# GNN + top-2 expert FFN kernel: ordering of the FFN constant loads on the SP queue against the attention buffers whose SBUF they reuse

A Trainium2 kernel in raw Bass, reviewed for correctness before it was run.

## The reference

~~~python
import numpy as np
import jax
import jax.numpy as jnp
def _softmax(x, axis=-1):
    return jax.nn.softmax(x, axis=axis)
def _gelu(x):
    return jax.nn.gelu(x, approximate=True)
def _silu(x):
    return jax.nn.silu(x)
def _sigmoid(x):
    return jax.nn.sigmoid(x)
def _layernorm(x, axis=-1, eps=1e-05):
    m = jnp.mean(x, axis=axis, keepdims=True)
    v = jnp.var(x, axis=axis, keepdims=True)
    return (x - m) / jnp.sqrt(v + eps)
def _scatter_add(tgt, idx, src, axis=0):
    return tgt.at[idx].add(src)
def _segment_sum(src, seg, n):
    return jax.ops.segment_sum(src, seg, n)
kernel_name = 'mk_gnn_ffn_d1_gnn_r8_d09e81'
def setup_inputs(seed: int=0):
    np.random.seed(seed)
    _w = jnp.asarray
    def _rec_inputs():
        import jax
        import jax.numpy as jnp
        _gk = jax.random.key(seed)
        x = -0.0005963 + 1.001 * jax.random.normal(jax.random.fold_in(_gk, 1), (384, 1024), jnp.float32)
        src = jax.random.randint(jax.random.fold_in(_gk, 2), (6144,), 0, 384, jnp.int32)
        dst = jnp.minimum((384 * jax.random.uniform(jax.random.fold_in(_gk, 3), (6144,)) ** 2.0).astype(jnp.int32), 3071)
        _o = jnp.argsort(dst, stable=True)
        src = src[_o]
        dst = dst[_o]
        edge_type_5 = jax.random.randint(jax.random.fold_in(_gk, 12), (6144,), 0, 5, jnp.int32)
        return (x, src, dst, edge_type_5)
    x, src, dst, edge_type_5 = _rec_inputs()
    def _L0_gnn_setup():
        import jax, jax.numpy as jnp
        import numpy as np
        N = 384
        E = 12288
        IN_F = 1024
        OUT_F = 1024
        H = 16
        D = OUT_F // H
        NUM_ETYPES = 4
        def _build_mask(edge_index, edge_type, edge_type_weights, dtype):
            src, dst = (edge_index[0], edge_index[1])
            w = jax.nn.softplus(edge_type_weights)
            mask = jnp.full((N, N), -jnp.inf, dtype=dtype)
            mask = mask.at[src, dst].set(w[edge_type - 1])
            diag = jnp.diagonal(mask)
            idx = jnp.arange(N)
            mask = mask.at[idx, idx].set(jnp.where(jnp.isneginf(diag), w[3], diag))
            return mask
        key = jax.random.key(seed)
        ks = jax.random.split(key, 20)
        p = lambda k, shape: jax.random.normal(k, shape, dtype=jnp.float32) * 0.02
        return {'x': jax.random.normal(ks[0], (N, IN_F), dtype=jnp.float32), 'edge_index': jax.random.randint(ks[1], (2, E), 0, N), 'edge_type': jax.random.randint(ks[2], (E,), 1, NUM_ETYPES + 1), 'edge_type_weights': jnp.ones((NUM_ETYPES,), jnp.float32) + 0.1 * jax.random.normal(ks[3], (NUM_ETYPES,), dtype=jnp.float32), 'wq': p(ks[4], (OUT_F, IN_F)), 'bq': p(ks[5], (OUT_F,)), 'wk': p(ks[6], (OUT_F, IN_F)), 'bk': p(ks[7], (OUT_F,)), 'wv': p(ks[8], (OUT_F, IN_F)), 'bv': p(ks[9], (OUT_F,)), 'wiq': p(ks[10], (OUT_F, OUT_F)), 'biq': p(ks[11], (OUT_F,)), 'wik': p(ks[12], (OUT_F, OUT_F)), 'bik': p(ks[13], (OUT_F,)), 'wiv': p(ks[14], (OUT_F, OUT_F)), 'biv': p(ks[15], (OUT_F,)), 'wo': p(ks[16], (OUT_F, OUT_F)), 'bo': p(ks[17], (OUT_F,))}
    _L0_gnn_all = _L0_gnn_setup()
    _L0_gnn_in = {k: v for k, v in _L0_gnn_all.items() if k in ('edge_type_weights', 'wq', 'bq', 'wk', 'bk', 'wv', 'bv', 'wiq', 'biq', 'wik', 'bik', 'wiv', 'biv', 'wo', 'bo')}
    del _L0_gnn_all
    def _L0_ffn_setup():
        import jax, jax.numpy as jnp
        import numpy as np
        D, H, E, K = (1024, 512, 8, 2)
        B, T = (2, 256)
        def _layernorm(x, g, b, eps=1e-05):
            mu = jnp.mean(x, axis=-1, keepdims=True)
            var = jnp.mean(jnp.square(x - mu), axis=-1, keepdims=True)
            return (x - mu) * jax.lax.rsqrt(var + eps) * g + b
        def _expert(x, g, b, W1, b1, W2, b2, Wo, bo):
            x = _layernorm(x, g, b)
            x1 = x @ W1 + b1
            x2 = jnp.clip(x @ W2 + b2, -20.0, 20.0)
            hidden = jnp.clip(x1 * (x2 * jax.nn.sigmoid(x2)), -10000.0, 10000.0)
            return jnp.clip(hidden @ Wo + bo, -10000.0, 10000.0)
        key = jax.random.key(seed)
        ks = jax.random.split(key, 6)
        s = 0.02
        return {'x': jax.random.normal(ks[0], (B, T, D), jnp.float32), 'ln_g': jnp.ones((D,), jnp.float32), 'ln_b': jnp.zeros((D,), jnp.float32), 'router_w': jax.random.normal(ks[1], (D, E), jnp.float32) * s, 'eg': jnp.ones((E, D), jnp.float32), 'eb': jnp.zeros((E, D), jnp.float32), 'W1': jax.random.normal(ks[2], (E, D, H), jnp.float32) * s, 'b1': jnp.zeros((E, H), jnp.float32), 'W2': jax.random.normal(ks[3], (E, D, H), jnp.float32) * s, 'b2': jnp.zeros((E, H), jnp.float32), 'Wo': jax.random.normal(ks[4], (E, H, D), jnp.float32) * s, 'bo': jnp.zeros((E, D), jnp.float32)}
    _L0_ffn_all = _L0_ffn_setup()
    _L0_ffn_in = {k: v for k, v in _L0_ffn_all.items() if k in ('ln_g', 'ln_b', 'router_w', 'eg', 'eb', 'W1', 'b1', 'W2', 'b2', 'Wo', 'bo')}
    del _L0_ffn_all
    return {'x': x, 'src': src, 'dst': dst, 'edge_type_5': edge_type_5, 'L0_gnn_edge_type_weights': _L0_gnn_in['edge_type_weights'], 'L0_gnn_wq': _L0_gnn_in['wq'], 'L0_gnn_bq': _L0_gnn_in['bq'], 'L0_gnn_wk': _L0_gnn_in['wk'], 'L0_gnn_bk': _L0_gnn_in['bk'], 'L0_gnn_wv': _L0_gnn_in['wv'], 'L0_gnn_bv': _L0_gnn_in['bv'], 'L0_gnn_wiq': _L0_gnn_in['wiq'], 'L0_gnn_biq': _L0_gnn_in['biq'], 'L0_gnn_wik': _L0_gnn_in['wik'], 'L0_gnn_bik': _L0_gnn_in['bik'], 'L0_gnn_wiv': _L0_gnn_in['wiv'], 'L0_gnn_biv': _L0_gnn_in['biv'], 'L0_gnn_wo': _L0_gnn_in['wo'], 'L0_gnn_bo': _L0_gnn_in['bo'], 'L0_ffn_ln_g': _L0_ffn_in['ln_g'], 'L0_ffn_ln_b': _L0_ffn_in['ln_b'], 'L0_ffn_router_w': _L0_ffn_in['router_w'], 'L0_ffn_eg': _L0_ffn_in['eg'], 'L0_ffn_eb': _L0_ffn_in['eb'], 'L0_ffn_W1': _L0_ffn_in['W1'], 'L0_ffn_b1': _L0_ffn_in['b1'], 'L0_ffn_W2': _L0_ffn_in['W2'], 'L0_ffn_b2': _L0_ffn_in['b2'], 'L0_ffn_Wo': _L0_ffn_in['Wo'], 'L0_ffn_bo': _L0_ffn_in['bo']}
def reference(x, src, dst, edge_type_5, L0_gnn_edge_type_weights, L0_gnn_wq, L0_gnn_bq, L0_gnn_wk, L0_gnn_bk, L0_gnn_wv, L0_gnn_bv, L0_gnn_wiq, L0_gnn_biq, L0_gnn_wik, L0_gnn_bik, L0_gnn_wiv, L0_gnn_biv, L0_gnn_wo, L0_gnn_bo, L0_ffn_ln_g, L0_ffn_ln_b, L0_ffn_router_w, L0_ffn_eg, L0_ffn_eb, L0_ffn_W1, L0_ffn_b1, L0_ffn_W2, L0_ffn_b2, L0_ffn_Wo, L0_ffn_bo):
    import jax
    import jax.numpy as jnp
    def _L0_gnn_ref(x, edge_index, edge_type, edge_type_weights, wq, bq, wk, bk, wv, bv, wiq, biq, wik, bik, wiv, biv, wo, bo):
        import jax, jax.numpy as jnp
        import numpy as np
        N = 384
        E = 12288
        IN_F = 1024
        OUT_F = 1024
        H = 16
        D = OUT_F // H
        NUM_ETYPES = 4
        def _build_mask(edge_index, edge_type, edge_type_weights, dtype):
            src, dst = (edge_index[0], edge_index[1])
            w = jax.nn.softplus(edge_type_weights)
            mask = jnp.full((N, N), -jnp.inf, dtype=dtype)
            mask = mask.at[src, dst].set(w[edge_type - 1])
            diag = jnp.diagonal(mask)
            idx = jnp.arange(N)
            mask = mask.at[idx, idx].set(jnp.where(jnp.isneginf(diag), w[3], diag))
            return mask
        q = x @ wq.T + bq
        k = x @ wk.T + bk
        v = x @ wv.T + bv
        q2 = (q @ wiq.T + biq).reshape(N, H, D).transpose(1, 0, 2)
        k2 = (k @ wik.T + bik).reshape(N, H, D).transpose(1, 0, 2)
        v2 = (v @ wiv.T + biv).reshape(N, H, D).transpose(1, 0, 2)
        mask = _build_mask(edge_index, edge_type, edge_type_weights, x.dtype)
        scale = 1.0 / np.sqrt(D).astype(np.float32)
        scores = jnp.einsum('hnd,hmd->hnm', q2, k2) * scale + mask[None]
        attn = jax.nn.softmax(scores, axis=-1)
        out = jnp.einsum('hnm,hmd->hnd', attn, v2)
        out = out.transpose(1, 0, 2).reshape(N, OUT_F)
        return out @ wo.T + bo
    def _L0_ffn_ref(x, ln_g, ln_b, router_w, eg, eb, W1, b1, W2, b2, Wo, bo):
        import jax, jax.numpy as jnp
        import numpy as np
        D, H, E, K = (1024, 512, 8, 2)
        B, T = (2, 256)
        def _layernorm(x, g, b, eps=1e-05):
            mu = jnp.mean(x, axis=-1, keepdims=True)
            var = jnp.mean(jnp.square(x - mu), axis=-1, keepdims=True)
            return (x - mu) * jax.lax.rsqrt(var + eps) * g + b
        def _expert(x, g, b, W1, b1, W2, b2, Wo, bo):
            x = _layernorm(x, g, b)
            x1 = x @ W1 + b1
            x2 = jnp.clip(x @ W2 + b2, -20.0, 20.0)
            hidden = jnp.clip(x1 * (x2 * jax.nn.sigmoid(x2)), -10000.0, 10000.0)
            return jnp.clip(hidden @ Wo + bo, -10000.0, 10000.0)
        Bb, Tt, Dd = x.shape
        xf = _layernorm(x.reshape(-1, Dd), ln_g, ln_b)
        N = xf.shape[0]
        logits = xf @ router_w
        scores, idx = jax.lax.top_k(logits, K)
        gate = jax.nn.softmax(scores, axis=-1)
        gates_e = jnp.zeros((N, E), xf.dtype).at[jnp.arange(N)[:, None], idx].add(gate)
        def body(acc, p):
            gcol, g, b, w1, bb1, w2, bb2, wo, bbo = p
            return (acc + gcol[:, None] * _expert(xf, g, b, w1, bb1, w2, bb2, wo, bbo), None)
        out, _ = jax.lax.scan(body, jnp.zeros_like(xf), (gates_e.T, eg, eb, W1, b1, W2, b2, Wo, bo))
        return out.reshape(Bb, Tt, Dd)
    edge_index = jnp.stack([src, dst])
    x = x + _L0_gnn_ref(_layernorm(x, axis=-1), edge_index, edge_type_5, L0_gnn_edge_type_weights, L0_gnn_wq, L0_gnn_bq, L0_gnn_wk, L0_gnn_bk, L0_gnn_wv, L0_gnn_bv, L0_gnn_wiq, L0_gnn_biq, L0_gnn_wik, L0_gnn_bik, L0_gnn_wiv, L0_gnn_biv, L0_gnn_wo, L0_gnn_bo)
    x = x + _L0_ffn_ref(_layernorm(x, axis=-1)[None], L0_ffn_ln_g, L0_ffn_ln_b, L0_ffn_router_w, L0_ffn_eg, L0_ffn_eb, L0_ffn_W1, L0_ffn_b1, L0_ffn_W2, L0_ffn_b2, L0_ffn_Wo, L0_ffn_bo)[0]
    return x
_drawn_inputs = setup_inputs
def setup_inputs(seed=0):
    import zlib
    import numpy as np
    out = dict(_drawn_inputs(seed))
    spreads = {'L0_ffn_ln_g': (1.0, 0.2),
     'L0_ffn_ln_b': (0.0, 0.1),
     'L0_ffn_eg': (1.0, 0.6),
     'L0_ffn_eb': (0.0, 0.702),
     'L0_ffn_b1': (0.0, 0.646),
     'L0_ffn_b2': (0.0, 0.625),
     'L0_ffn_bo': (0.0, 0.1)}
    factors = {'L0_gnn_edge_type_weights': 6.319,
     'L0_gnn_wq': 4.013,
     'L0_gnn_bq': 8.0,
     'L0_gnn_wk': 4.129,
     'L0_gnn_bk': 8.0,
     'L0_gnn_bv': 6.33,
     'L0_gnn_wiq': 4.087,
     'L0_gnn_biq': 8.0,
     'L0_gnn_wik': 4.203,
     'L0_gnn_bik': 8.0,
     'L0_gnn_biv': 3.586}
    for name, (base, spread) in spreads.items():
        noise = np.random.default_rng([zlib.crc32(name.encode()), seed]).standard_normal(out[name].shape)
        drawn = base * np.exp(spread * noise) if base else spread * noise
        out[name] = jnp.asarray(drawn.astype(out[name].dtype))
    for name, factor in factors.items():
        out[name] = (out[name] * factor).astype(out[name].dtype)
    return out
~~~

## The kernel before

This version failed with a data race:

~~~text
RaceCondition: Single-core race (core 0)
WRITE(rws) without proper synchronization with prior op WRITE(at_lo) which is DVE instruction #347, but this WRITE is only synchronized with DVE instructions through #332. The current op is SDMA packets on HWDGE queue of SP (qSPDynamicHW) engines 0,1,2,3,4,5,6,7,8,9,10,11,12,13,14,15 (#40 on engine 0).
Prior Instruction I-2177 : DVE TensorTensor wait:S[at_hi_done]>=41 out=[dt.float32r@at_lo_set+1536:[[2304, 128], [1, 384]]] in=[dt.float32@ps_set+2048:[[4096, 128], [1, 384]], dt.float32@at_hi_set+1536:[[2304, 128], [1, 384]]] op=AluOpType.subtract  update:S[at_lo_done]++1
Current Instruction I-121 :  SP DMACopy out=[dt.float32@rws_set:[[64, 128], [1, 64]]] in=[dt.float32@in_rw_set:[[64, 128], [1, 64]]] queue=qSPDynamicHW mode=Copy oob_is_err=True cce_op=AluOpType.bypass single_packet=False ant_dge_precooked=True  update:S[ffn_in]+=16
~~~

Parts that the change does not touch are left out, as marked.

~~~python
from contextlib import ExitStack, contextmanager
import numpy as np
import concourse.bass as bass
from concourse import mybir
from concourse.alu_op_type import AluOpType as ALU
F32 = mybir.dt.float32
F32R = mybir.dt.float32r
F16 = mybir.dt.float16
I32 = mybir.dt.int32
U32 = mybir.dt.uint32
ACT = mybir.ActivationFunctionType
AX = mybir.AxisListType.X
P = 128
N = 384
NT = N // P
D = 1024
KT = D // P
HEADS = 16
HD = D // HEADS
EDGES = 6144
EG = EDGES // P
NE = 8
HF = 512
HT = HF // P
EPS = 1e-5
NEG = -1e30
BIG = 3.0e38
CK = 4
CW = 512
CE = CK * CW
GNN_CHUNKS = 7 * 4
EXP_CHUNKS = 6
CAP = P
WARM_UP = 24
WIN = 2
PIECE = 12
# ... lines 37 to 44 left out
EXPERT_ORDER = expert_order()
CHUNKS = GNN_CHUNKS + len(EXPERT_ORDER)
RAWS = 7
OUT_LAST = GNN_CHUNKS - 1
LNB_FREE = OUT_LAST + 8
XF_FREE = LNB_FREE + 1
UP_LAST = CHUNKS - 5
SLOT = [c % 3 for c in range(OUT_LAST)] + [4] + [(3, 0, 1, 2, 4)[j % 5] for j in range(len(EXPERT_ORDER))]
RAW = [c % 3 if c < OUT_LAST else (c - OUT_LAST) % 5 if c < LNB_FREE else (5, 6, 3, 4, 0, 1, 2)[(c - LNB_FREE) % RAWS] for c in range(CHUNKS)]
FIRST = GNN_CHUNKS + 5
LAST = (NE - 2, NE - 1)
# ... lines 56 to 61 left out
def gnn_ffn(nc, x, src, dst, ety, srcb, dstb, ew, wg, bcols, bo, lng, lnb, lnbc_in, rw, egc, ebc, wf, b1, b2, be, out):
    ctx = ExitStack()
    with ctx:
        def sem(name):
            return ctx.enter_context(nc.semaphore(name))
        def psum(name, shape, dt=F32):
            return ctx.enter_context(nc.psum_tensor(name, shape, dt))
        def sb(stack, name, shape, dt):
            return stack.enter_context(nc.sbuf_tensor(name, shape, dt))
        raw = sb(ctx, "raw", [P, 3, CE], F32)
        hi = [sb(ctx, f"hi{s}", [P, CE], F32R) for s in range(3)]
        lo = [sb(ctx, f"lo{s}", [P, CE], F32R) for s in range(3)]
        ident = sb(ctx, "ident", [P, P], F32)
        small = sb(ctx, "small", [P, 70], F32)
        gbias = sb(ctx, "gbias", [P, 6, KT], F32)
        gnn = ExitStack()
        with gnn:
            xt_hi = sb(gnn, "xt_hi", [P, KT, N], F32R)
            xt_lo = sb(gnn, "xt_lo", [P, KT, N], F32R)
            t_hi = sb(gnn, "t_hi", [P, KT, N], F32R)
            t_lo = sb(gnn, "t_lo", [P, KT, N], F32R)
            v_hi = sb(gnn, "v_hi", [P, NT, D], F32R)
            v_lo = sb(gnn, "v_lo", [P, NT, D], F32R)
            mask8 = sb(gnn, "mask8", [P, NT, N], F32)
            with ExitStack() as early:
                xin = sb(early, "xin", [P, NT, D], F32)
                src_i = sb(early, "src_i", [P, 2, PIECE * P], I32)
                dst_i = sb(early, "dst_i", [P, 2, PIECE * P], I32)
                keyb = sb(early, "keyb", [P, PIECE * P], F32)
                eqt = sb(early, "eqt", [P, 2, WIN * P], F32)
                wterm = sb(early, "wterm", [P, 4, EG], F32)
                dump = sb(early, "dump", [P, EG], F32)
                later = sb(early, "later", [P, WIN * P], F32)
            k_hi = sb(gnn, "k_hi", [P, KT, N], F32R)
            k_lo = sb(gnn, "k_lo", [P, KT, N], F32R)
            pr = sb(gnn, "pr", [P, 3, NT, N], F32)
            at_hi = sb(gnn, "at_hi", [P, 2, NT, N], F32R)
            at_lo = sb(gnn, "at_lo", [P, 2, NT, N], F32R)
            cols = sb(gnn, "cols", [P, 3, EG], I32)
            colf = sb(gnn, "colf", [P, 6, EG], F32)
            bits = sb(gnn, "bits", [P, 2, EG], I32)
            ewb = sb(gnn, "ewb", [P, 4, 4], F32)
        q_hi, q_lo = xt_hi, xt_lo
        with ExitStack() as ffn:
            xres = sb(ffn, "xres", [P, NT, D], F32)
            raw5 = sb(ffn, "raw5", [P, CE], F32)
            lngb, lnbb = raw5[:, 0:D], raw5[:, D:2 * D]
            x2sg = sb(ffn, "x2sg", [P, 2 * CW], F32)
            x2c, sg, bob = x2sg[:, 0:CW], x2sg[:, CW:2 * CW], x2sg[:, 0:D]
            with ExitStack() as last:
                yg = sb(last, "yg", [P, 2 * NT, D], F32)
            xg = sb(ffn, "xg", [P, 2, D], F32)
            xg_hi = sb(ffn, "xg_hi", [P, 2, KT, P], F32R)
            xg_lo = sb(ffn, "xg_lo", [P, 2, KT, P], F32R)
            hi.append(sb(ffn, "hi3", [P, CE], F32R))
            lo.append(sb(ffn, "lo3", [P, CE], F32R))
            with ExitStack() as over:
                over_wo_hi, over_wo_lo = sb(over, "over_wo_hi", [P, CE], F32R), sb(over, "over_wo_lo", [P, CE], F32R)
            raws = [raw[:, j, :] for j in range(3)] + [sb(ffn, f"raw{s}", [P, CE], F32)[:, :] for s in (3, 4)]
            brow_f = raws[4]
            hi += [sb(ffn, "hi4", [P, CE], F32R), over_wo_hi]
            lo += [sb(ffn, "lo4", [P, CE], F32R), over_wo_lo]
            with ExitStack() as experts:
                y = sb(experts, "y", [P, 2, D], F32)
            xfb = sb(ffn, "xfb", [P, NT + 1, D], F32)
            xf, u = xfb[:, 0:NT, :], xfb[:, NT, :]
            brow = sb(ffn, "brow", [P, 2 * D], F32R)
            with ExitStack() as router:
                xft = sb(router, "xft", [P, KT, P], F32)
            raws += [raw5[:, :], xfb[:, NT - 1:NT + 1, :].rearrange("p a d -> p (a d)")]
            hh = sb(ffn, "hh", [P, CW], F32)
            with ExitStack() as router2:
                slot_oh = sb(router2, "slot_oh", [P, NE, NT, P], F16)
            ht_hi = sb(ffn, "ht_hi", [P, 2, HT, P], F32R)
            ht_lo = sb(ffn, "ht_lo", [P, 2, HT, P], F32R)
            rws = sb(ffn, "rws", [P, KT, NE], F32)
            egb = sb(ffn, "egb", [P, 2, NE, KT], F32)
            sels = sb(ffn, "sels", [P, NE], F32)
            selx = sb(ffn, "selx", [P, 3, P], F32R)
            r8 = sb(ffn, "r8", [P, 12, NT, NE], F32)
            r3 = sb(ffn, "r3", [P, 10, NT], F32)
            sel16 = sb(ffn, "sel16", [P, NT, NE], F16)
            ones16 = sb(ffn, "ones16", [P, P], F16)
            later16 = sb(ffn, "later16", [P, P], F16)
            slots16 = sb(ffn, "slots16", [P, P], F16)
            tok16 = sb(ffn, "tok16", [P, NT], F16)
            slot_tok = sb(ffn, "slot_tok", [P, NE], U32)
            most = sb(ffn, "most", [P, 1], I32)
            over_cols = sb(ffn, "over_cols", [P, 2, KT], F32)
            lnbc, bw = over_cols[:, 0, :], over_cols[:, 1, :]
            rows_u = sb(ffn, "rows_u", [P, 2, NT], U32)
            xstat = sb(ffn, "xstat", [P, NT, 2, 6], F32)
            fmv = sb(ffn, "fmv", [P, NT, 4], F32)
            fr = sb(ffn, "fr", [P, NT, 8], F32)
        zbuf = nc.dram_tensor("z_rows", (N, D), F32, kind="Internal").ap()
        ybuf = nc.dram_tensor("y_rows", (LAST[0] * CAP, D), F32, kind="Internal").ap()
        mbuf = nc.dram_tensor("mask_rows", (N * N + WIN * P, 1), F32, kind="Internal").ap()
        mask_rows = mbuf[0:N * N, :].rearrange("(t p j) o -> p t (j o)", t=NT, p=P)
        ps = psum("ps", [P, 8, CW])
        B = [ps[:, i, :] for i in range(8)]
        raw_ready = [sem(f"raw_ready{s}") for s in range(RAWS)]
        hi_done, lo_done, chunk_used = sem("hi_done"), sem("lo_done"), sem("chunk_used")
        x_in = [sem(f"x_in{t}") for t in range(NT)]
        edges_in, bias_in, keys_in = sem("edges_in"), sem("bias_in"), [sem("keys_in0"), sem("keys_in1")]
        consts_ready = sem("consts_ready")
        stats_ready, rstd_ready, pool_chain = sem("stats_ready"), sem("rstd_ready"), sem("pool_chain")
        normed, x_turned, x_hi, x_lo = sem("normed"), sem("x_turned"), sem("x_hi"), sem("x_lo")
        dve_chain, act_chain = sem("dve_chain"), sem("act_chain")
        bank_hi, group_evacuated = sem("bank_hi"), sem("group_evacuated")
        types_ready, base_filled, base_ready, base_stored = sem("types_ready"), sem("base_filled"), sem("base_ready"), sem("base_stored")
        places_ready, scattered, mask_in = sem("places_ready"), sem("scattered"), sem("mask_in")
        score_ready, score_max, exp_done, normalised = (
            sem("score_ready"), sem("score_max"), sem("exp_done"), sem("normalised"))
        inverse_ready = sem("inverse_ready")
        p_turned, at_hi_done, at_lo_done = sem("p_turned"), sem("at_hi_done"), sem("at_lo_done")
        o_ready, o_hi_done, o_lo_done = sem("o_ready"), sem("o_hi_done"), sem("o_lo_done")
        proj_ready, resid_in = sem("proj_ready"), sem("resid_in")
        stored = sem("stored")
        ffn_in, rows_in, ffn_consts, rows_ready = sem("ffn_in"), sem("rows_in"), sem("ffn_consts"), sem("rows_ready")
        resid_ready, var_ready, fr_ready, z_ready = sem("resid_ready"), sem("var_ready"), sem("fr_ready"), sem("z_ready")
        xf_turned, xft_ready, logits_ready, z_stored = sem("xf_turned"), sem("xft_ready"), sem("logits_ready"), sem("z_stored")
        gap_ready, gates_ready, sel_ready, pos_ready = sem("gap_ready"), sem("gates_ready"), sem("sel_ready"), sem("pos_ready")
        slot_oh_ready, tok_summed, tok_ready, rows_u_ready = sem("slot_oh_ready"), sem("tok_summed"), sem("tok_ready"), sem("rows_u_ready")
        u_ready, bw_ready, dve_scaled = sem("u_ready"), sem("bw_ready"), sem("dve_scaled")
        gathered, sel_set = [sem("gathered0"), sem("gathered1")], sem("sel_set")
        xg_turned, xg_scaled, xg_hi_done, xg_lo_done = sem("xg_turned"), sem("xg_scaled"), sem("xg_hi_done"), sem("xg_lo_done")
        x2_clipped, silu_done, h_ready, h_turned, ht_hi_done, ht_lo_done = (
            sem("x2_clipped"), sem("silu_done"), sem("h_ready"), sem("h_turned"), sem("ht_hi_done"), sem("ht_lo_done"))
        y_ready, y_stored = sem("y_ready"), [sem("y_stored0"), sem("y_stored1")]
        y_rows_in = [[sem(f"y_rows_in{j}_{t}") for t in range(NT)] for j in range(2)]
        last_oh, last_oh_turned, last_oh_ready = sem("last_oh"), sem("last_oh_turned"), sem("last_oh_ready")
        slot_gates, y_half, y_hi_done, y_lo_done = sem("slot_gates"), sem("y_half"), sem("y_hi_done"), sem("y_lo_done")
        rows_scaled, tile_added, last_summed, out_ready = sem("rows_scaled"), sem("tile_added"), sem("last_summed"), sem("out_ready")
        most_ready, over_raw, over_cols_in = sem("most_ready"), [sem(f"over_raw{s}") for s in range(3)], sem("over_cols_in")
        over_w_hi, over_w_lo, over_expert, over_z_in = sem("over_w_hi"), sem("over_w_lo"), sem("over_expert"), sem("over_z_in")
        over_sel, over_turned, over_hi, over_lo = sem("over_sel"), sem("over_turned"), sem("over_hi"), sem("over_lo")
        over_up, over_clipped, over_silu, over_h = sem("over_up"), sem("over_clipped"), sem("over_silu"), sem("over_h")
        over_scaled, over_h_turned, over_h_hi, over_h_lo, over_down, over_added = (
            sem("over_scaled"), sem("over_h_turned"), sem("over_h_hi"), sem("over_h_lo"), sem("over_down"), sem("over_added"))
        over_dve = sem("over_dve")
        def f0(e):
            return GNN_CHUNKS + 6 * e - 2
        def up_chunks(e):
            return f0(e) + (2 if e == 0 else 0)
        stat = small[:, 0:36].rearrange("p (t k) -> p t k", t=NT)
        mv = small[:, 36:42].rearrange("p (t k) -> p t k", t=NT)
        rs = small[:, 42:48]
        halfneg = small[:, 48:49]
        negmax = small[:, 52:61].rearrange("p (b i) -> p b i", b=3)
        rsum = small[:, 61:70].rearrange("p (b i) -> p b i", b=3)
        rinv = small[:, 0:9].rearrange("p (b i) -> p b i", b=3)
        SCALE8 = 1.0 / 8.0
        HALVES = [(m, h) for m in range(6) for h in range(2)]
        NAMES = ["v1", "v2", "k1", "k2", "q1", "q2"]
        GATHERS = [(0, 0), (0, 1), (1, 0), (1, 1), (2, 0), (2, 1)]
        YG_SLOT = [0, 2, 4, 1, 3, 5]
        last_rows = raws[RAW[UP_LAST]][:, 0:2 * NT * P].rearrange("p (e t s) -> p e t s", e=2, t=NT)
        last_slots = hi[SLOT[UP_LAST]][:, D:D + 2 * NT * P].rearrange("p (e t s) -> p e t s", e=2, t=NT)
        y_hi = [hi[SLOT[c]][:, 0:D] for c in (UP_LAST, UP_LAST + 1)]
        y_lo = [lo[SLOT[c]][:, 0:D] for c in (UP_LAST, UP_LAST + 1)]
        slot_gate = r3[:, 7, 0:2]
        lg, eq, ranked, oh1, gates, oh2, pos, tmp, posm, over_gate = (r8[:, j, :, :] for j in range(10))
        SUM_BANKS = [(0, 1), (5, 6), (2, 7)]
        LOGITS = [B[0][:, 0:NE], B[0][:, NE:2 * NE], B[3][:, 4 * NE:5 * NE]]
        TOK_BANK = [B[2], B[4]] + [B[7]] * (NE - 2)
        def banks(group):
            return B[0:4] if group % 2 == 0 else B[4:8]
        X_HALVES = [(half, t) for half in range(2) for t in range(NT)]
        def x_bank(t, half):
            return B[4 * half + t]
        def f32(ap):
            return ap.bitcast(F32)
        def wait_lo(engine, c):
            engine.wait_ge(lo_done, c + 1)
        @contextmanager
        def crowded(engine, at_end=None):
            engine.wait_ge(most_ready, 1)
            tokens = engine.value_load(most[0:1, 0:1])
            with engine.If(tokens > CAP):
                with engine.Fori(0, NE) as e:
                    yield e
                if at_end is not None:
                    engine.wait_ge(*at_end)
        block = ctx.enter_context(nc.Block())
        @block.sync
        def _(sp):
            xv = x.rearrange("(t p) d -> p t d", p=P)
            for t in range(NT):
                sp.dma_start(xin[:, t, :], xv[:, t, :]).then_inc(x_in[t], 16)
            def load(c):
                if raw_before(c) is not None:
                    wait_lo(sp, raw_before(c))
                srcw = wg[c] if c < GNN_CHUNKS else wf[EXPERT_ORDER[c - GNN_CHUNKS][0], EXPERT_ORDER[c - GNN_CHUNKS][1]]
                sp.dma_start(raws[RAW[c]], srcw).then_inc(raw_ready[RAW[c]], 16)
            for c in range(GNN_CHUNKS + 2):
                load(c)
                if c == 3:
                    sp.wait_ge(base_ready, 1)
                    sp.dma_start(mask_rows, mask8[:, :, :]).then_inc(base_stored, 16)
            sp.wait_ge(score_ready, NT * HEADS)
            for t in range(NT):
                sp.dma_start(xres[:, t, :], xv[:, t, :]).then_inc(resid_in, 16)
            for a, b in ((bob, bo), (lngb, lng), (lnbb, lnb)):
                sp.dma_start(a, b.partition_broadcast(P)).then_inc(resid_in, 16)
            for a, b in ((rws[:, :, :], rw), (lnbc, lnbc_in), (egb[:, 0, :, :], egc), (egb[:, 1, :, :], ebc)):
                sp.dma_start(a, b).then_inc(ffn_in, 16)
            sp.wait_ge(rows_in, 1)
            for r in (0, 32):
                for a, cut in ((b1, slice(0, CW)), (b2, slice(CW, 2 * CW)), (be, slice(D, 2 * D))):
                    sp.dma_start(brow_f[r:r + NE, cut], a).then_inc(ffn_in, 16)
            for c in (GNN_CHUNKS + 2, GNN_CHUNKS + 4, GNN_CHUNKS + 5):
                load(c)
            sp.wait_ge(rows_ready, 1)
            load(GNN_CHUNKS + 3)
            for t in range(NT):
                sp.wait_ge(z_ready, t + 1)
                sp.dma_start(zbuf[t * P:(t + 1) * P, :], xf[:, t, :]).then_inc(z_stored, 16)
                if t == 1:
                    load(GNN_CHUNKS + 6)
                    sp.wait_ge(var_ready, 2 * NT)
                    load(LNB_FREE)
            sp.wait_ge(gathered[0], 16)
            def y_store(e, par):
                sp.wait_ge(y_ready, e + 1)
                sp.dma_start(ybuf[e * CAP:(e + 1) * CAP, :], y[:, par, :]).then_inc(y_stored[par], 16)
            stores = 0
            for c in range(XF_FREE, CHUNKS):
                if stores < LAST[0] and c == min(f0(stores + 2) + 8, CHUNKS - 1):
                    y_store(stores, stores % 2)
                    stores += 1
                if c == XF_FREE:
                    sp.wait_ge(sel_set, 1)
                load(c)
            with crowded(sp, at_end=(over_added, NE * (NT - 1))) as e:
                sp.wait_ge(over_expert, e + 1)
                sp.wait_ge(over_sel, e + 1)
                for j in range(EXP_CHUNKS):
                    if j >= 3:
                        sp.wait_ge(over_w_lo, e * EXP_CHUNKS + (j - 2))
                    sp.dma_start(raws[j % 3], wf[bass.ds(e, 1), j].rearrange("o p c -> (o p) c")).then_inc(over_raw[j % 3], 16)
                for j, a in enumerate((egc, ebc)):
                    sp.dma_start(over_cols[:, j, :], a[:, bass.ds(e, 1), :].rearrange("p o k -> p (o k)")).then_inc(over_cols_in, 16)
                for t in range(1, NT):
                    if t > 1:
                        sp.wait_ge(over_turned, e * (NT - 1) + (t - 1))
                    sp.dma_start(xg[:, 1, :], zbuf[t * P:(t + 1) * P, :]).then_inc(over_z_in, 16)
            for n in range(2 * NT):
                rows, cut = slice(n % NT * P, (n % NT + 1) * P), slice(n // NT * CW, (n // NT + 1) * CW)
                sp.wait_ge(out_ready, n + 1)
                sp.dma_start(out[rows, cut], xres[:, n % NT, cut]).then_inc(stored, 16)
            sp.wait_ge(stored, 16 * 2 * NT)
        @block.gpsimd
        def _(pool):
            chain = [0]
            def link(ins):
                chain[0] += 1
                ins.then_inc(pool_chain, 1)
                pool.wait_ge(pool_chain, chain[0])
            pool.memset(halfneg, -0.5).then_inc(consts_ready, 1)
            link(pool.memset(ident[:, :], 0.0))
            pool.affine_select(out=ident[:, :], in_=ident[:, :], compare_op=ALU.not_equal, fill=1.0, base=0,
                               pattern=[[-1, P]], channel_multiplier=1).then_inc(consts_ready, 1)
            link(pool.memset(later[:, :], 1.0))
            pool.affine_select(out=later[:, :], in_=later[:, :], compare_op=ALU.is_gt, fill=0.0, base=0,
                               pattern=[[1, WIN * P]], channel_multiplier=-1).then_inc(consts_ready, 1)
            pool.iota(dump[:, :].rearrange("p (g w) -> p g w", w=WIN), pattern=[[0, EG // WIN], [P, WIN]], base=N * N, channel_multiplier=1,
                      allow_small_or_imprecise_dtypes=True).then_inc(consts_ready, 1)
            for t in range(NT):
                pool.wait_ge(stats_ready, t + 1)
                link(pool.tensor_scalar(rs[:, t:t + 1], mv[:, t, 1:2], EPS, None, ALU.add))
                pool.tensor_tensor(rs[:, 3 + t:4 + t], rs[:, t:t + 1], halfneg, ALU.pow).then_inc(rstd_ready, 1)
            link(pool.memset(mask8[:, :, :], NEG))
            for t in range(NT):
                pool.affine_select(out=mask8[:, t, t * P:(t + 1) * P], in_=mask8[:, t, t * P:(t + 1) * P], compare_op=ALU.not_equal,
                                   fill=0.0, base=0, pattern=[[-1, P]], channel_multiplier=1).then_inc(base_filled, 1)
            pool.wait_ge(base_stored, 16)
            for g in range(EG):
                pool.wait_ge(places_ready, g // PIECE + 1)
                if g and g % WIN == 0:
                    pool.wait_ge(scattered, 16 * g)
                pool.indirect_dma_start(out=mbuf[:, :], out_offset=bass.IndirectOffsetOnAxis(ap=bits[:, 1, g:g + 1], axis=0),
                                        in_=colf[:, 5, g:g + 1], in_offset=None).then_inc(scattered, 16)
            pool.wait_ge(scattered, 16 * EG)
            pool.dma_start(mask8[:, :, :], mask_rows).then_inc(mask_in, 16)
            link(pool.memset(sels[:, :], 0.0))
            for base in (0, -32):
                link(pool.affine_select(out=sels[:, :], in_=sels[:, :], compare_op=ALU.not_equal, fill=1.0, base=base,
                                        pattern=[[-1, NE]], channel_multiplier=1))
            pool.memset(ones16[:, :], 1.0).then_inc(ffn_consts, 1)
            link(pool.memset(later16[:, :], 1.0))
            pool.affine_select(out=later16[:, :], in_=later16[:, :], compare_op=ALU.is_gt, fill=0.0, base=0,
                               pattern=[[1, P]], channel_multiplier=-1).then_inc(ffn_consts, 1)
            pool.iota(slots16[:, :], pattern=[[1, P]], base=0, channel_multiplier=0,
                      allow_small_or_imprecise_dtypes=True).then_inc(ffn_consts, 1)
            pool.iota(tok16[:, :], pattern=[[P, NT]], base=0, channel_multiplier=1,
                      allow_small_or_imprecise_dtypes=True).then_inc(ffn_consts, 1)
            pool.iota(r8[:, 10, :, :], pattern=[[0, NT], [-1, NE]], base=NE, channel_multiplier=0,
                      allow_small_or_imprecise_dtypes=True).then_inc(ffn_consts, 1)
            pool.iota(r8[:, 11, :, :], pattern=[[0, NT], [CAP, NE]], base=0, channel_multiplier=0,
                      allow_small_or_imprecise_dtypes=True).then_inc(ffn_consts, 1)
            for h in range(HEADS):
                for i in range(NT):
                    if i < 2:
                        pool.wait_ge(inverse_ready, 2 * h + i + 1)
                    pool.tensor_scalar(pr[:, h % 3, i, :], pr[:, h % 3, i, :], rinv[:, h % 3, i:i + 1], None,
                                       ALU.mult).then_inc(normalised, 1)
            def add_bias(t):
                pool.tensor_tensor(xres[:, t, :], xres[:, t, :], bob, ALU.add).then_inc(resid_ready, 1)
            pool.wait_ge(resid_in, 16 * 6)
            add_bias(0)
            pool.wait_ge(o_ready, HEADS)
            pool.memset(brow_f[:, :], 0.0).then_inc(rows_in, 1)
            for t in range(1, NT):
                add_bias(t)
            for t in range(NT):
                pool.wait_ge(var_ready, 2 * t + 1)
                pool.tensor_tensor(fr[:, t, 4:5], fr[:, t, 0:1], halfneg, ALU.pow).then_inc(fr_ready, 1)
                pool.wait_ge(var_ready, 2 * t + 2)
                link(pool.tensor_tensor(fr[:, t, 6:7], fr[:, t, 1:2], halfneg, ALU.pow))
                pool.tensor_tensor(fr[:, t, 5:6], fr[:, t, 3:4], fr[:, t, 6:7], ALU.mult).then_inc(fr_ready, 1)
            def gather_rows(n):
                t, j = GATHERS[n]
                pool.indirect_dma_start(out=yg[:, YG_SLOT[n], :], out_offset=None, in_=ybuf[:, :],
                                        in_offset=bass.IndirectOffsetOnAxis(ap=rows_u[:, j, t:t + 1], axis=0)).then_inc(y_rows_in[j][t], 16)
            def gather_tokens(e, par):
                pool.indirect_dma_start(out=xg[:, par, :], out_offset=None, in_=zbuf[:, :],
                                        in_offset=bass.IndirectOffsetOnAxis(ap=slot_tok[:, e:e + 1], axis=0)).then_inc(gathered[par], 16)
            def select(e, slot):
                pool.tensor_copy(selx[:, slot, :], sels[:, e:e + 1].to_broadcast([P, P])).then_inc(sel_set, 1)
            pool.wait_ge(z_stored, 16 * NT)
            pool.wait_ge(tok_ready, 1)
            gather_tokens(0, 0)
            pool.wait_ge(tok_ready, 2)
            gather_tokens(1, 1)
            select(0, 0)
            select(1, 1)
            pool.wait_ge(tok_ready, 3)
            select(2, 2)
            for e in range(NE):
                if e < NE - 2:
                    pool.wait_ge(xg_lo_done, 2 * e + 2)
                    gather_tokens(e + 2, e % 2)
                if e == NE - 1:
                    pool.wait_ge(rows_u_ready, 1)
                    pool.wait_ge(y_stored[0], 16 * 3)
                    pool.wait_ge(y_stored[1], 16 * 3)
                    for n in range(3):
                        gather_rows(n)
                if e == NE - 1:
                    pool.wait_ge(chunk_used, up_chunks(e) + 4)
                    for n in range(3, 6):
                        gather_rows(n)
                    for n in (4, 5):
                        t, j = GATHERS[n]
                        pool.wait_ge(rows_scaled, n - 3)
                        ins = pool.tensor_tensor(xres[:, t, :], xres[:, t, :], yg[:, YG_SLOT[n], :], ALU.add)
                        if n == 4:
                            link(ins)
                    ins.then_inc(tile_added, 1)
                if 1 <= e < NE - 2:
                    pool.wait_ge(chunk_used, f0(e) + 5)
                    select(e + 2, (e + 2) % 3)
        @block.scalar
        def _(act):
            for j, a in enumerate((src, dst, ety)):
                act.dma_start(cols[:, j, :], a).then_inc(edges_in, 16)
            act.dma_start(gbias[:, :, :], bcols).then_inc(bias_in, 16)
            act.dma_start(ewb[:, 0, :], ew.partition_broadcast(P)).then_inc(bias_in, 16)
            def keys(q):
                if q >= 2:
                    act.wait_ge(places_ready, q - 1)
                for a, b in ((src_i, srcb), (dst_i, dstb)):
                    act.dma_start(a[:, q % 2, :], b[q * PIECE * P:(q + 1) * PIECE * P].partition_broadcast(P)).then_inc(keys_in[q % 2], 16)
            def split_hi(c):
                act.wait_ge(raw_ready[RAW[c]], 16 * raw_loads(c))
                if before(c):
                    act.wait_ge(chunk_used, before(c))
                act.activation(hi[SLOT[c]][:, :], raws[RAW[c]], ACT.Copy).then_inc(hi_done, 1)
            chain = [0]
            def link(ins):
                chain[0] += 1
                ins.then_inc(act_chain, 1)
                act.wait_ge(act_chain, chain[0])
            split_hi(0)
            for half, t in X_HALVES:
                act.wait_ge(x_turned, 2 * t + half + 1)
                act.activation(xt_hi[:, CK * half:CK * (half + 1), t * P:(t + 1) * P],
                               x_bank(t, half).rearrange("p (k n) -> p k n", k=CK), ACT.Copy).then_inc(x_hi, 1)
            split_hi(1)
            def evac(i):
                m, h = HALVES[i]
                group = i
                act.wait_ge(chunk_used, 2 * i + 2)
                if NAMES[m] == "v2":
                    for t in range(NT):
                        act.activation(v_hi[:, t, h * CW:(h + 1) * CW], banks(group)[t][:, :], ACT.Copy).then_inc(bank_hi, 1)
                    return
                to = {"v1": t_hi, "k1": t_hi, "q1": t_hi, "k2": k_hi, "q2": q_hi}[NAMES[m]]
                for b in range(4):
                    o = 4 * h + b
                    act.activation(to[:, o, :], banks(group)[b][:, 0:N], ACT.Identity,
                                   bias=gbias[:, m, o:o + 1]).then_inc(bank_hi, 1)
            for i in range(12):
                split_hi(2 * i + 2)
                split_hi(2 * i + 3)
                if i == 0:
                    act.wait_ge(bias_in, 32)
# ... lines 469 to 585 left out
        def _(dve):
# ... lines 587 to 697 left out
            FIRST_TILE, OTHERS = (slice(0, 1), 1), (slice(1, NT), NT)
# ... lines 699 to 1194 left out
_INS = ["x", "src", "dst", "ety", "srcb", "dstb", "ew", "wg", "bcols", "bo", "lng", "lnb", "lnbc", "rw", "egc", "ebc", "wf", "b1", "b2", "be"]
# ... lines 1196 to 1217 left out
def kernel(**inputs):
# ... lines 1219 to 1222 left out
    args = [nc.dram_tensor(f"in_{n}", arrays[n].shape, mybir.dt.from_np(arrays[n].dtype), kind="ExternalInput").ap() for n in _INS]
    out = nc.dram_tensor("out_0", (N, D), F32, kind="ExternalOutput").ap()
# ... lines 1225 to 1228 left out
~~~

## The change

The FFN phase reuses the SBUF of the GNN phase, and SP prefetches the router weights, the layer-norm columns and the expert gain and bias columns while attention finishes. This version holds those four loads until `rows_in`, which the Pool engine raises only after `o_ready` has counted all sixteen heads. The loads therefore land once the attention operands are dead. The bias-row loads and the later weight chunks keep their place behind the same wait.

~~~diff
--- before.py
+++ after.py
@@ -262,11 +262,11 @@
             for t in range(NT):
                 sp.dma_start(xres[:, t, :], xv[:, t, :]).then_inc(resid_in, 16)
             for a, b in ((bob, bo), (lngb, lng), (lnbb, lnb)):
                 sp.dma_start(a, b.partition_broadcast(P)).then_inc(resid_in, 16)
+            sp.wait_ge(rows_in, 1)
             for a, b in ((rws[:, :, :], rw), (lnbc, lnbc_in), (egb[:, 0, :, :], egc), (egb[:, 1, :, :], ebc)):
                 sp.dma_start(a, b).then_inc(ffn_in, 16)
-            sp.wait_ge(rows_in, 1)
             for r in (0, 32):
                 for a, cut in ((b1, slice(0, CW)), (b2, slice(CW, 2 * CW)), (be, slice(D, 2 * D))):
                     sp.dma_start(brow_f[r:r + NE, cut], a).then_inc(ffn_in, 16)
             for c in (GNN_CHUNKS + 2, GNN_CHUNKS + 4, GNN_CHUNKS + 5):
~~~

## The check

The check is the build for the chip, then a run in the instruction-level simulator with its race detector on. The run must end, and the outputs must be finite and agree with the reference within bounds. The ways it can end:

A. it passes
B. a data race: two accesses to the same memory (SBUF, PSUM or DRAM) that nothing orders, a PSUM bank conflict among them
C. a semaphore race: a wait that different increments can meet, or an increment or clear that is not ordered with a wait and can change what the wait sees
D. deadlock or hang: instructions wait on each other for ever, whether the build finds the cycle, the simulator stops, or the run times out
E. NaN or inf turns up in an output or on the way
F. wrong values: finite, but they differ from the reference by more than the check allows
G. a read of memory that was never written or still holds another tile's data, or an access out of bounds
H. the build refuses the kernel: no space, an operand or instruction that the hardware rules do not allow, or a check of the builder such as low-precision accumulation
I. the chip stops the program with an error

## The review, before the run

**The reported race.** `rows_in` comes from `pool.memset(brow_f[:, :], 0.0)`, which follows `pool.wait_ge(o_ready, HEADS)`. PE can finish head 15 only after DVE has written that head's `at_lo`. The chain from the last `at_lo` write to the `rws` DMA is therefore DVE, PE, Pool, SP. The same chain covers `egb` and `lnbc`, so the race is closed.

**Deadlock.** Before its `o_ready` wait, Pool needs `resid_in` at 96. The six DMAs that supply it (three `xres`, then `bob`, `lngb`, `lnbb`) are still issued ahead of the moved wait. SP already waited on `rows_in` a few lines later. Only a hidden consumer of `ffn_in` inside the head loop could now hang, which is unlikely.

**Counts.** `ffn_in` still receives 4 + 6 DMAs, 160 in all. `rows_in` is raised once and awaited once.

**Layout, per partition, in bytes from the start of `gnn`.**
- `mask8` ends at 78336. After `early` is released, `k_hi`, `k_lo` and `pr` end at 116736.
- `at_hi` is 116736–125952, `at_lo` 125952–135168, `cols` starts at 135168, and `ewb` ends at 137344.
- On the FFN side, `brow` ends at 122880, `hh` at 124928, `ht_hi` at 129024 and `ht_lo` at 133120.
- Then come `rws` 133120–133376, `egb` to 133888, `sels` 133888–133920, `selx` to 135456 and `r8` from there.

The race report confirms this. `rws` is `at_lo` elements 1792–1856, inside the reported 1536–1920.

**The least trusted place: `sels`.** It occupies `at_lo` elements 1984–1992. That is buffer 1, tile 2 (elements 1920–2304). Even without relying on the exact sum, the report puts `rws` in `at_lo`, and `sels` starts only 768 bytes after `rws`, so it is also inside.

Pool fills it with `link(pool.memset(sels[:, :], 0.0))` and two `affine_select`s, before `for h in range(HEADS)`. Every odd head then has DVE write `at_lo[:, 1, 2, :]` on all 128 partitions, last in head 15. Nothing shown rewrites `sels` afterwards.

After attention, `select(e, slot)` copies `sels[:, e:e+1]` into `selx`. It receives low parts of head 15's transposed softmax instead of ones at partitions e and e+32.

The race detector has nothing to report here. Pool's `sels` writes precede its `normalised` increments, which reach DVE through PE and ACT. Pool's later read follows `o_ready`. Every access is ordered, but the contents are wrong. The change moves only SP's DMAs and leaves this early Pool write alone.

**Effect.** `selx` is evidently the selector that picks an expert's row of `brow` (b1, b2, bo) for a matmul. Low parts are tiny, so the biases almost vanish. The inputs give b1 a spread of 0.646 and b2 0.625, comparable to the projections they join. The output stays finite but is well outside any bound.

**Other early Pool constants.**
- `r8[:, 10]` and `r8[:, 11]` are 136416–136608, in `colf`.
- `ones16` and `later16` lie over `colf`, `bits` and the first bytes of `ewb`; `slots16` covers the rest of `ewb` and beyond, and `tok16` follows past `ewb`. All of these are past `at_lo`.
- Their old contents are dead after `pool.wait_ge(scattered, 16 * EG)` and the `places_ready` waits.

**Other aliases.**
- `xres`, `raw5` and `x2sg` cover `xt_hi`/`xt_lo` (q), dead at `score_ready` 48.
- `brow_f` covers `mask8` and `k_hi`, and is cleared after `o_ready`.
- `raws[3]` covers `v_lo`, and is loaded after `rows_in`.
- `selx` straddles `at_lo` and `cols`, and is written after `o_ready`.

**Shapes, dtypes, build, PSUM.** None of these changed, and the previous version built and ran into head 13.

Chances: A 6, B 6, C 2, D 3, E 1, F 80, G 1, H 1, I 0.

Forecast: F

## The result

The version read memory that it had not written, or went out of bounds.

~~~text
RuntimeError: Attempt to read data for sbuf tensor sels (id: 65) accessed memory that's potentially conflicting with
  - at_lo (line 70, 
~~~

## The repair

A later version passed the same check. Against the failing version:

~~~diff
--- before.py
+++ after.py
@@ -86,27 +86,27 @@
             with ExitStack() as early:
                 xin = sb(early, "xin", [P, NT, D], F32)
                 src_i = sb(early, "src_i", [P, 2, PIECE * P], I32)
                 dst_i = sb(early, "dst_i", [P, 2, PIECE * P], I32)
                 keyb = sb(early, "keyb", [P, PIECE * P], F32)
                 eqt = sb(early, "eqt", [P, 2, WIN * P], F32)
                 wterm = sb(early, "wterm", [P, 4, EG], F32)
                 dump = sb(early, "dump", [P, EG], F32)
                 later = sb(early, "later", [P, WIN * P], F32)
+                cols = sb(early, "cols", [P, 3, EG], I32)
+                colf = sb(early, "colf", [P, 6, EG], F32)
+                bits = sb(early, "bits", [P, 2, EG], I32)
+                ewb = sb(early, "ewb", [P, 4, 4], F32)
             k_hi = sb(gnn, "k_hi", [P, KT, N], F32R)
             k_lo = sb(gnn, "k_lo", [P, KT, N], F32R)
             pr = sb(gnn, "pr", [P, 3, NT, N], F32)
             at_hi = sb(gnn, "at_hi", [P, 2, NT, N], F32R)
             at_lo = sb(gnn, "at_lo", [P, 2, NT, N], F32R)
-            cols = sb(gnn, "cols", [P, 3, EG], I32)
-            colf = sb(gnn, "colf", [P, 6, EG], F32)
-            bits = sb(gnn, "bits", [P, 2, EG], I32)
-            ewb = sb(gnn, "ewb", [P, 4, 4], F32)
         q_hi, q_lo = xt_hi, xt_lo
         with ExitStack() as ffn:
             xres = sb(ffn, "xres", [P, NT, D], F32)
             raw5 = sb(ffn, "raw5", [P, CE], F32)
             lngb, lnbb = raw5[:, 0:D], raw5[:, D:2 * D]
             x2sg = sb(ffn, "x2sg", [P, 2 * CW], F32)
             x2c, sg, bob = x2sg[:, 0:CW], x2sg[:, CW:2 * CW], x2sg[:, 0:D]
             with ExitStack() as last:
                 yg = sb(last, "yg", [P, 2 * NT, D], F32)
@@ -130,22 +130,22 @@
                 xft = sb(router, "xft", [P, KT, P], F32)
             raws += [raw5[:, :], xfb[:, NT - 1:NT + 1, :].rearrange("p a d -> p (a d)")]
             hh = sb(ffn, "hh", [P, CW], F32)
             with ExitStack() as router2:
                 slot_oh = sb(router2, "slot_oh", [P, NE, NT, P], F16)
             ht_hi = sb(ffn, "ht_hi", [P, 2, HT, P], F32R)
             ht_lo = sb(ffn, "ht_lo", [P, 2, HT, P], F32R)
             rws = sb(ffn, "rws", [P, KT, NE], F32)
             egb = sb(ffn, "egb", [P, 2, NE, KT], F32)
-            sels = sb(ffn, "sels", [P, NE], F32)
             selx = sb(ffn, "selx", [P, 3, P], F32R)
             r8 = sb(ffn, "r8", [P, 12, NT, NE], F32)
             r3 = sb(ffn, "r3", [P, 10, NT], F32)
+            sels = sb(ffn, "sels", [P, NE], F32)
             sel16 = sb(ffn, "sel16", [P, NT, NE], F16)
             ones16 = sb(ffn, "ones16", [P, P], F16)
             later16 = sb(ffn, "later16", [P, P], F16)
             slots16 = sb(ffn, "slots16", [P, P], F16)
             tok16 = sb(ffn, "tok16", [P, NT], F16)
             slot_tok = sb(ffn, "slot_tok", [P, NE], U32)
             most = sb(ffn, "most", [P, 1], I32)
             over_cols = sb(ffn, "over_cols", [P, 2, KT], F32)
             lnbc, bw = over_cols[:, 0, :], over_cols[:, 1, :]
~~~

## Which parts matter

Each of these was run through the same check:

- only the part of the repair at lines 95 to 95 (from `k_hi = sb(gnn, "k_hi", [P, KT, N], F32R)`) of the failing version: was refused by the build ("ValueError: Tensor name 'cols' already used (TensorDebugInfo(tensor_name='cols', format='NHC', shape=VecI64([128, 3, 48]))) /   line 1229, in kernel: gnn_ffn(nc, *args, out) /   line 104, in gnn_ffn: cols = sb(gnn, "cols", [P, 3, EG], I32)")
- only the part of the repair at lines 143 to 143 (from `sel16 = sb(ffn, "sel16", [P, NT, NE], F16)`) of the failing version: was refused by the build ("ValueError: Tensor name 'sels' already used (TensorDebugInfo(tensor_name='sels', format='NC', shape=VecI64([128, 8]))) /   line 1226, in kernel: gnn_ffn(nc, *args, out) /   line 143, in gnn_ffn: sels = sb(ffn, "sels", [P, NE], F32)")
- the repair without its part at lines 100 to 103 (from `cols = sb(gnn, "cols", [P, 3, EG], I32)`) of the failing version: was refused by the build ("ValueError: Tensor name 'cols' already used (TensorDebugInfo(tensor_name='cols', format='NHC', shape=VecI64([128, 3, 48]))) /   line 1229, in kernel: gnn_ffn(nc, *args, out) /   line 104, in gnn_ffn: cols = sb(gnn, "cols", [P, 3, EG], I32)")
- the repair without its part at lines 139 to 139 (from `sels = sb(ffn, "sels", [P, NE], F32)`) of the failing version: was refused by the build ("ValueError: Tensor name 'sels' already used (TensorDebugInfo(tensor_name='sels', format='NC', shape=VecI64([128, 8]))) /   line 1226, in kernel: gnn_ffn(nc, *args, out) /   line 143, in gnn_ffn: sels = sb(ffn, "sels", [P, NE], F32)")

## Why

**The fault.** `sels = sb(ffn, "sels", [P, NE], F32)` shares bytes with `at_lo`, and Pool fills it before the attention heads write `at_lo`. The changed lines did not cause this. They leave the layout and the Pool code alone, so the fault was already in the version that stopped at the race on `rws`.

**Where the bytes lie.** Offsets are bytes per partition from the common start of `gnn` and `ffn`.
- `mask8` ends at 78336, and `early` is released there. `k_hi`, `k_lo` and `pr` then end at 116736, and `at_hi` at 125952. `at_lo` covers 125952–135168.
- On the FFN side `ht_lo` ends at 133120, `rws` at 133376 and `egb` at 133888. `sels` is 133888–133920.
- `sels` is therefore elements 1984–1992 of `at_lo`: buffer 1, tile 2, which spans 1920–2304.

The earlier race report supports the sum. It shows `rws` colliding with a write at `at_lo_set+1536`, and `rws` works out at element 1792. Its wait `S[at_hi_done]>=41` is 13·3 + 2, so that write belongs to head 13, tile 1, in buffer 1.

**The order of events.**
1. Pool waits for `scattered, 16 * EG`. It then runs `link(pool.memset(sels[:, :], 0.0))` and the two `affine_select`s.
2. Only afterwards does Pool enter `for h in range(HEADS)` and increment `normalised`. The transposes and the `at_lo` writes of each head depend on that.
3. Odd heads write buffer 1, head 15 last. The bytes of `sels` now hold `at_lo`.
4. After `o_ready`, `z_stored` and `tok_ready`, Pool runs `select(0, 0)`, which copies `sels[:, e:e+1]` into `selx`. Nothing in the code shown has refilled `sels`.

The simulator refuses most reads through one tensor of bytes that another tensor wrote last, this one among them, and so it stops: "sbuf tensor sels (id: 65) accessed memory that's potentially conflicting with - at_lo". The message is cut off and does not name the reading instruction. The in-place `affine_select`s read `sels` before any head has written `at_lo`, which leaves `select` as the likely reader.

**The repair.** By the address sums, the line that matters is the declaration of `sels` moved below `r3`. `selx` then takes 133888–135424, `r8` ends at 136576 and `r3` at 136696. `sels` becomes 136704–136736, beyond the end of `at_lo`, so no head overwrites it. The constants then survive until `select` reads them, and the repair as a whole passed.

The second part moves `cols`, `colf`, `bits` and `ewb` into `early`, at 125376–127552, over the end of `at_hi` and the start of `at_lo`. `gnn` then ends at 135168, and nothing in `ffn` above that byte shares memory with a `gnn` tensor. By arithmetic this part cannot cure the fault alone: neither `at_lo` nor `sels` would move (not run).

**What is not settled.** The four part runs decide nothing. Each left a name declared twice, and the build refused it ("Tensor name 'cols' already used", "Tensor name 'sels' already used").

Moving `sels` alone is the smallest candidate (not run). It would put `sels` over the first 32 bytes of `colf` row 5. The scatter's reads of row 5 are finished by `pool.wait_ge(scattered, 16 * EG)`. Whether the check would accept that version is open.

The moved `sp.wait_ge(rows_in, 1)` stays in the version that passed. The race on `rws` was not reported again.

## On a chip

Yes. By the layout and the order in the code, `select` would copy low parts of head 15's attention into `selx` with no error to stop it, and the expert biases that `selx` appears to pick out would come out wrong. This rests on the code and the address sums; no chip run is shown, and the use of `selx` is inferred from the names and from the rows 0 and 32 shared by `sels` and `brow_f`.

## The review in hindsight

The review named the cause: the right tensor, the right `at_lo` tile, the early Pool fill and the late `select`. It chose F, and the result is G.

"Every access is ordered, but the contents are wrong" was right. The step that went wrong is the one from there straight to "The output stays finite but is well outside any bound". It asked whether the race detector would object and then went on to the final values. It did not ask whether the simulator would let the read happen at all. The simulator refuses most reads through one tensor of bytes that another tensor wrote last, and the review had just shown exactly that: `sels` read after `at_lo` was written. Case G covers memory that "still holds another tile's data", yet G was given 1.

The forecast that the race on `rws` was closed agrees with the run, which reported no race. The review also rightly found by address that the other early Pool constants escape `at_lo`: `r8` rows 10 and 11, `ones16`, `later16`, `slots16` and `tok16` all lie beyond `at_lo`. The same sums show that moving `sels` past `r3` takes it clear of `at_lo`.

## What to carry to other kernels

When a later phase reuses an earlier phase's SBUF, add up the offsets of every constant that is written early, and check that no tensor of the old phase on those bytes is written again before the constant is read. When a race is reported on one such tensor, check its neighbours too: here `rws` was reported and `sels`, 768 bytes further on, had the same overlap. An order that satisfies the race detector does not show that the contents survive, and this simulator stops at most reads of bytes overwritten through another tensor, before any output is compared.
